# Two-layer transformer forward: quantised FFN, grouped-query attention, and top-6 mixture of experts

A Trainium2 kernel in raw Bass, and a series of changes to it. Each change is traced through the code, then its result is given.

Raw engine programs for SP, Pool, PE, ACT and DVE share SBUF buffers and the eight PSUM banks of `ps`, and only semaphores order one engine against another. Float32 operands are split into high and low float32r parts, and `three` sums three of their products. B is 4, and the split counts of nine per turn (`9 * i + 6 + h`) give G = 4, so `NSTEP` is 16. Attention is a software pipeline over (batch, head) steps: a prologue of trips k = 0 to 4, then trips k = 5 to 20 in each of NKV turns, with the stages after the query product trailing by their `LAG_` constants. In bank 7 PE accumulates the output projection of the four heads of a batch, DVE adds it into `x_sb` and raises `y_added`, and PE awaits that count before it opens the bank for the next batch.

## The inputs

The reference program's inputs, by name, type and shape:

~~~text
x: float32 [4, 256, 256]
itok_BxS_13_99985: int32 [4, 256]
ctx_2048: float32 [4, 256, 256]
mask_1xSxS2_ff0: float32 [1, 256, 256]
L0_ffn_w1: float32 [1024, 256]
L0_ffn_w2: float32 [256, 1024]
L1_xattn_Wq: float32 [256, 2048]
L1_xattn_bq: float32 [2048]
L1_xattn_Wk: float32 [256, 512]
L1_xattn_bk: float32 [512]
L1_xattn_Wv: float32 [256, 512]
L1_xattn_bv: float32 [512]
L1_xattn_Wo: float32 [2048, 256]
L1_xattn_qn_w: float32 [128]
L1_xattn_kn_w: float32 [128]
L1_ffn_gate_w: float32 [256, 32]
L1_ffn_wg: float32 [32, 256, 96]
L1_ffn_wu: float32 [32, 256, 96]
L1_ffn_wd: float32 [32, 96, 256]
L1_ffn_sg: float32 [256, 192]
L1_ffn_su: float32 [256, 192]
L1_ffn_sd: float32 [192, 256]
~~~

## The kernel

This version passes the check below. Parts that the changes do not touch are left out, as marked.

~~~python
from contextlib import ExitStack
import concourse.bass as bass
from concourse import mybir
F32 = mybir.dt.float32
F32R = mybir.dt.float32r
BF16 = mybir.dt.bfloat16
I32 = mybir.dt.int32
ALU = mybir.AluOpType
ACT = mybir.ActivationFunctionType
AX = mybir.AxisListType
P = 128
MAGIC = 12582912.0
def build_program(nc, x, itok, ctx_in, mask_in, w1, w2, Wq, bq, Wk, bk, Wv, bv, Wo, qn_w, kn_w,
                  gate_w, wg, wu, wd, sg, su, sd, out):
    B, S, D = x.shape
    T = B * S
    NT = T // P
    ND = D // P
    NE0 = ctx_in.shape[0]
    SPAN = 12500 // NE0
    FF = w1.shape[0]
    NF = FF // P
    HD = qn_w.shape[0]
    NKV = Wk.shape[1] // HD
    NH = Wq.shape[1] // HD
    G = NH // NKV
    NE, _, FE = wg.shape
    FS = sg.shape[1]
    TOPK = 6
    HALF = T // 2
    NHALF = 2
    LN_EPS, Q_EPS, RMS_EPS = 1e-5, 1e-5, 1e-6
    with ExitStack() as ctx:
        stacks = [ctx]
        def sb(name, shape, dt=F32):
            return stacks[-1].enter_context(nc.sbuf_tensor(name, shape, dt))
        def sem(name):
            return ctx.enter_context(nc.semaphore(name))
# ... lines 39 to 55 left out
        bqT = sb("bqT", [P, NH])
        bkv = sb("bkv", [P, 2, NKV * HD])
        knq = sb("knq", [P, HD])
        gw_r = sb("gw_r", [P, ND, NE])
        gw_h = sb("gw_h", [P, ND, NE], F32R)
        gw_l = sb("gw_l", [P, ND, NE], F32R)
        ps = ctx.enter_context(nc.psum_tensor("ps", [P, 8, 512], F32))
# ... lines 63 to 77 left out
        k_n = sb("k_n", [P, 2, HD])
        qnb = k_n[:, 0, :]
        kT_h = sb("kT_h", [P, B, S], F32R)
        kT_l = sb("kT_l", [P, B, S], F32R)
# ... lines 82 to 88 left out
        sc = sb("sc", [P, 2, 2, S])
        nmax = sb("nmax", [P, 2, 2])
        esum = sb("esum", [P, 2, 2])
        einv = sb("einv", [P, 2, 2])
# ... lines 93 to 130 left out
        EG = 4
        GF = EG * FE
        JT = GF // P
        NG = NE // EG
# ... lines 135 to 148 left out
        NS = 2
        FSH = FS // NS
# ... lines 151 to 162 left out
        yT = xn[:, :, :].rearrange("p a b -> p (a b)").rearrange("p (d t) -> p d t", d=ND)
        load = {n: sem("ld_" + n) for n in ("x0", "x1", "ctx", "itok", "w1", "w2", "small", "bkv", "knq", "mask", "gate",
                                            "wq", "wkv", "wo", "moe", "shared")}
        consts_made = sem("consts_made")
# ... lines 167 to 205 left out
        small_ready = sem("small_ready")
        knq_made = sem("knq_made")
        kv_split = sem("kv_split")
        wq_split = sem("wq_split")
# ... lines 210 to 220 left out
        q_ps = sem("q_ps")
        q_hi = sem("q_hi")
        q_squared = sem("q_squared")
        q_lo = sem("q_lo")
        q_ss = sem("q_ss")
# ... lines 226 to 239 left out
        y_done = sem("y_done")
        y_added = sem("y_added")
        wo_used = sem("wo_used")
        gw_split = sem("gw_split")
        shared_split = sem("shared_split")
        moe_split = sem("moe_split")
        sel_made = sem("sel_made")
        gate_ps = sem("gate_ps")
        gate_sig = sem("gate_sig")
# ... lines 249 to 270 left out
        XT_UNITS = NHALF * ND
        def three(pe, dst, wh, wl, vh, vl, start, stop, **kw):
            pe.matmul(dst, wh, vh, start=start, stop=False, **kw)
            pe.matmul(dst, wh, vl, start=False, stop=False, **kw)
            return pe.matmul(dst, wl, vh, start=False, stop=stop, **kw)
        block = ctx.enter_context(nc.Block())
        LAG_S, LAG_T, LAG_PV, LAG_WO = 1, 3, 4, 5
        LAG_EXP = 2
        NSTEP = B * G
        FIRST = LAG_WO
        UPG = JT * NHALF
        UNITS = 2 * UPG
        LAG_DOWN = 2
        def kv_batch(k):
            return (k + 3) // G if k % G == 1 else None
        @block.sync
        def _(sp):
            x_v = x.rearrange("b (t p) d -> p (b t) d", p=P)
            for n in range(NHALF):
                sp.dma_start(x_sb[:, n * NT // 2:(n + 1) * NT // 2, :],
                             x_v[:, n * NT // 2:(n + 1) * NT // 2, :]).then_inc(load[f"x{n}"], 16)
            sp.dma_start(ctx_sb[:, :, :], ctx_in.rearrange("b (t p) d -> p (b t) d", p=P)).then_inc(load["ctx"], 16)
            sp.dma_start(itok_sb[:, :], itok.rearrange("b s -> (b s)").unsqueeze(0).broadcast_to([P, T])).then_inc(load["itok"], 16)
            sp.dma_start(w1_sb[:, :, :], w1.rearrange("(t p) d -> p t d", p=P)).then_inc(load["w1"], 16)
            sp.dma_start(w2_sb[:, :, :], w2.rearrange("(t p) d -> p t d", p=P)).then_inc(load["w2"], 16)
            sp.dma_start(smalls[0:NH, :], bq.rearrange("(h d) -> h d", d=HD)).then_inc(load["small"], 16)
            sp.dma_start(smalls[NH:NH + 1, :], qn_w.unsqueeze(0)).then_inc(load["small"], 16)
            sp.dma_start(smalls[NH + 1:NH + 2, :], kn_w.unsqueeze(0)).then_inc(load["small"], 16)
            sp.dma_start(bkv[:, 0, :], bk.unsqueeze(0).broadcast_to([P, NKV * HD])).then_inc(load["bkv"], 16)
            sp.dma_start(bkv[:, 1, :], bv.unsqueeze(0).broadcast_to([P, NKV * HD])).then_inc(load["bkv"], 16)
            sp.dma_start(qnb, qn_w.unsqueeze(0).broadcast_to([P, HD])).then_inc(load["knq"], 16)
            sp.dma_start(knq[:, :], kn_w.unsqueeze(0).broadcast_to([P, HD])).then_inc(load["knq"], 16)
            sp.dma_start(mask_sb[:, :, :], mask_in[0].rearrange("(t p) k -> p t k", p=P)).then_inc(load["mask"], 16)
            sp.dma_start(gw_r[:, :, :], gate_w.rearrange("(t p) e -> p t e", p=P)).then_inc(load["gate"], 16)
            def load_heads(kv, after):
                if after:
                    sp.wait_ge(kv_split, kv)
                sp.dma_start(wkv_r[:, :, 0:HD], Wk.rearrange("(t p) n -> p t n", p=P)[:, :, bass.ds(kv * HD, HD)]).then_inc(load["wkv"], 16)
                sp.dma_start(wkv_r[:, :, HD:2 * HD], Wv.rearrange("(t p) n -> p t n", p=P)[:, :, bass.ds(kv * HD, HD)]).then_inc(load["wkv"], 16)
                if after:
                    sp.wait_ge(wq_split, kv * G)
                sp.dma_start(wq_r[:, :, :], Wq.rearrange("(t p) n -> p t n", p=P)[:, :, bass.ds(kv * G * HD, G * HD)]).then_inc(load["wq"], 16)
                if after:
                    sp.wait_ge(wo_split, kv * G)
                sp.dma_start(wo_r[:, :, :], Wo.rearrange("(h p) n -> p h n", p=P)[:, bass.ds(kv * G, G), :]).then_inc(load["wo"], 16)
            load_heads(0, False)
            with sp.Fori(1, NKV) as kv:
                load_heads(kv, True)
            sp.wait_ge(x2_ready, NT)
            for n, w in enumerate((sg, su)):
                sp.dma_start(sgu_r[:, n, :, :], w.rearrange("(t p) f -> p t f", p=P)).then_inc(load["shared"], 16)
            sp.dma_start(sd_r[:, :, :], sd.rearrange("(t p) d -> p t d", p=FSH)).then_inc(load["shared"], 16)
            wd_v = wd.rearrange("e f d -> (e f) d").rearrange("(j p) d -> p j d", p=P)
            def load_experts(g):
                for t in range(ND):
                    sp.dma_start(wg_r[:, t, :].rearrange("p (e f) -> p e f", f=FE),
                                 wg[bass.ds(g * EG, EG), t * P:(t + 1) * P, :].rearrange("e p f -> p e f")).then_inc(load["moe"], 16)
                    sp.dma_start(wu_r[:, t, :].rearrange("p (e f) -> p e f", f=FE),
                                 wu[bass.ds(g * EG, EG), t * P:(t + 1) * P, :].rearrange("e p f -> p e f")).then_inc(load["moe"], 16)
                sp.dma_start(wd_r[:, :, :], wd_v[:, bass.ds(g * JT, JT), :]).then_inc(load["moe"], 16)
# ... lines 331 to 339 left out
        def wait_alone(eng, semaphore, value, passed):
            eng.wait_ge(semaphore, value)
            if not isinstance(value, int):
                eng.sem_inc(passed, 1)
        def run_attention(eng, body):
            for k in range(FIRST):
                body(0, k, False)
            with eng.Fori(0, NKV - 1) as i:
                for k in range(FIRST, FIRST + NSTEP):
                    body(i, k, False)
            for k in range(FIRST, FIRST + NSTEP):
                body(NKV - 1, k, True)
        def run_experts(eng, body):
            for k in range(LAG_DOWN):
                body(0, k, False)
            with eng.Fori(0, NG // 2 - 1) as i:
                for k in range(LAG_DOWN, LAG_DOWN + UNITS):
                    body(i, k, False)
            for k in range(LAG_DOWN, LAG_DOWN + UNITS):
                body(NG // 2 - 1, k, True)
        @block.gpsimd
        def _(pool):
            step = [0]
            def link(ins):
                step[0] += 1
                ins.then_inc(pool_step, 1)
                pool.wait_ge(pool_step, step[0])
# ... lines 367 to 374 left out
            def norm_scale(n):
                pool.wait_ge(stat_ready, n + 1)
                pool.tensor_tensor(rstd[:, :], veps[:, :], neg_half[:, :], ALU.pow).then_inc(rstd_ready, 1)
# ... lines 378 to 381 left out
            for u in range(NE0 * ND * NHALF):
# ... lines 383 to 385 left out
                    pool.wait_ge(emask_made, 1)
                pool.tensor_tensor(m_t[:, u % 2, :], m_t[:, u % 2, :], emask[:, e, n * HALF:(n + 1) * HALF],
                                   ALU.mult).then_inc(masked, 1)
            def split(h, l, r, done):
                step[0] += 1
                pool.tensor_copy(h, r).then_inc(pool_step, 1)
                pool.wait_ge(pool_step, step[0])
                pool.tensor_tensor(l, r, h.bitcast(F32), ALU.subtract).then_inc(done, 1)
            pool.wait_ge(load["wkv"], 32)
            split(wkv_h[:, :, :], wkv_l[:, :, :], wkv_r[:, :, :], kv_split)
            pool.wait_ge(load["wq"], 16)
            for h in range(G):
                split(wq_h[:, :, h * HD:(h + 1) * HD], wq_l[:, :, h * HD:(h + 1) * HD],
                      wq_r[:, :, h * HD:(h + 1) * HD], wq_split)
            pool.wait_ge(load["wo"], 16)
            for h in range(G):
                split(wo_h[:, h, :], wo_l[:, h, :], wo_r[:, h, :], wo_split)
            pool.wait_ge(load["gate"], 16)
            split(gw_h[:, :, :], gw_l[:, :, :], gw_r[:, :, :], gw_split)
            pool.wait_ge(load["knq"], 32)
            pool.tensor_tensor(knq[:, :], knq[:, :], qnb, ALU.mult).then_inc(knq_made, 1)
            norm_scale(1)
            for t in range(NT):
                pool.wait_ge(h_round, t + 1)
                if t >= 2:
                    pool.wait_ge(hT_ps, t - 1)
                pool.tensor_scalar(h_q[:, t % 2, :], h_sb[:, t % 2, :], -MAGIC, None, ALU.add).then_inc(hq_ready, 1)
            norm_scale(2)
            def split_in_loop(h, l, r, done, value):
                pool.tensor_copy(h, r).then_inc(chain, 1)
                pool.wait_ge(chain, value)
                pool.tensor_tensor(l, r, h.bitcast(F32), ALU.subtract).then_inc(done, 1)
            def attention(i, k, last):
                def live(j):
                    return j >= 0 and not (last and j >= NSTEP)
                b = kv_batch(k - 1)
                b = 0 if k == 0 else b
                if b is not None and not (last and b >= B):
                    c = B * i + b
                    wait_alone(pool, kv_biased, c + 1, pool_waits)
                    pool.tensor_copy(v_h[:, b % B, :, :], kv_sb[:, :, HD:2 * HD]).then_inc(v_split, 1)
                    pool.wait_ge(v_split, 2 * c + 1)
                    pool.tensor_tensor(v_l[:, b % B, :, :], kv_sb[:, :, HD:2 * HD], v_h[:, b % B, :, :].bitcast(F32),
                                       ALU.subtract).then_inc(v_split, 1)
                    pool.wait_ge(k_ve_ready, c + 1)
                    pool.tensor_tensor(k_rs[:, :], k_ve[:, :], neg_half[:, 0:2], ALU.pow).then_inc(k_rs_ready, 1)
                j = k - LAG_S
                if live(j):
                    pool.wait_ge(q_ve_ready, NSTEP * i + j + 1)
                    pool.tensor_tensor(q_rs[:, j % 2, :], q_ve[:, j % 2, :], neg_half[:, 0:2], ALU.pow).then_inc(q_rs_ready, 1)
                j = k - LAG_EXP
                if live(j):
                    wait_alone(pool, s_inv, NSTEP * i + j + 1, pool_waits)
                    for t in range(2):
                        pool.tensor_scalar(sc[:, j % 2, t, :], sc[:, j % 2, t, :], einv[:, j % 2, t:t + 1], 1.0,
                                           ALU.mult, ALU.mult).then_inc(s_normed, 1)
                if last or k < FIRST:
                    return
                if k == 4 * (B - 1) - 3 + 1:
                    wait_alone(pool, load["wkv"], 32 * i + 64, pool_waits)
                    wait_alone(pool, kv_ps, B * i + B, pool_waits)
                    split_in_loop(wkv_h[:, :, :], wkv_l[:, :, :], wkv_r[:, :, :], kv_split, 9 * i + 1)
                h = k - (NSTEP - G + 1)
                if 0 <= h < G:
                    if h == 0:
                        wait_alone(pool, load["wq"], 16 * i + 32, pool_waits)
                    wait_alone(pool, q_ps, NSTEP * i + NSTEP - G + h + 1, pool_waits)
                    split_in_loop(wq_h[:, :, h * HD:(h + 1) * HD], wq_l[:, :, h * HD:(h + 1) * HD],
                                  wq_r[:, :, h * HD:(h + 1) * HD], wq_split, 9 * i + 2 + h)
                hs = [k - 18] if 18 <= k < 20 else [2, 3] if k == 20 else []
                for h in hs:
                    if h == 0:
                        wait_alone(pool, load["wo"], 16 * i + 32, pool_waits)
                    wait_alone(pool, wo_used, NSTEP * i + NSTEP - G + h + 1, pool_waits)
                    split_in_loop(wo_h[:, h, :], wo_l[:, h, :], wo_r[:, h, :], wo_split, 9 * i + 6 + h)
            run_attention(pool, attention)
            for part in range(3):
                s_v = sel[part * NE:(part + 1) * NE, :]
                link(pool.memset(s_v, 1.0))
                link(pool.affine_select(out=s_v, in_=s_v, compare_op=ALU.is_ge, fill=0.0, base=0,
                                        pattern=[[1, NE * FE]], channel_multiplier=-FE))
                last = pool.affine_select(out=s_v, in_=s_v, compare_op=ALU.is_ge, fill=0.0, base=FE - 1,
                                          pattern=[[-1, NE * FE]], channel_multiplier=FE)
                last.then_inc(sel_made, 1)
                pool.wait_ge(sel_made, part + 1)
            pool.wait_ge(load["shared"], 48)
            split(sgu_h[:, 0, :, :], sgu_l[:, 0, :, :], sgu_r[:, 0, :, :], shared_split)
            split(sgu_h[:, 1, :, :], sgu_l[:, 1, :, :], sgu_r[:, 1, :, :], shared_split)
            split(sd_h[:, :, :], sd_l[:, :, :], sd_r[:, :, :], shared_split)
            def split_group(g, slot, first):
                wait_alone(pool, load["moe"], (g + 1) * 16 * (2 * ND + 1), pool_waits)
                if not first:
                    wait_alone(pool, e_down, (g - 1) * UPG + NS * NHALF, pool_waits)
                n = 0
                parts = [(wg_h, wg_l, wg_r, t) for t in range(ND)] + [(wu_h, wu_l, wu_r, t) for t in range(ND)]
                for h, l, r, t in parts:
                    n += 1
                    pool.tensor_copy(h[:, slot, t, :], r[:, t, :]).then_inc(moe_chain, 1)
                    pool.wait_ge(moe_chain, g * 6 + n)
                    pool.tensor_tensor(l[:, slot, t, :], r[:, t, :], h[:, slot, t, :].bitcast(F32), ALU.subtract).then_inc(moe_split, 1)
                for a, b in ((0, 2), (2, JT)):
                    n += 1
                    pool.tensor_copy(wd_h[:, slot, a:b, :], wd_r[:, a:b, :]).then_inc(moe_chain, 1)
                    pool.wait_ge(moe_chain, g * 6 + n)
                    pool.tensor_tensor(wd_l[:, slot, a:b, :], wd_r[:, a:b, :], wd_h[:, slot, a:b, :].bitcast(F32), ALU.subtract).then_inc(moe_split, 1)
# ... lines 491 to 497 left out
        def _(pe):
            def to_feature_major(src, dst_sem, bank0, n, ready=None):
                for d in range(ND):
                    for t in range(NT // 2):
                        last = pe.transpose(ps[:, bank0 + ND * n + d, t * P:(t + 1) * P],
                                            src[:, n * NT // 2 + t, d * P:(d + 1) * P], ident[:, :])
                    last.then_inc(dst_sem, 1)
            def norm_transposes(m, bank0):
                for n in range(NHALF):
                    pe.wait_ge(xn_ready, m * NHALF + n + 1)
                    to_feature_major(xn, xT_ps, bank0, n)
# ... lines 509 to 567 left out
            def ffn_up(t):
                if t >= 2:
                    pe.wait_ge(h_ready, t - 1)
                for h in range(2):
                    for d in range(ND):
                        last = pe.matmul(ps[:, 2 * (t % 2) + h, :], xqT[:, d, t * P:(t + 1) * P],
                                         w1T[:, d, h * 512:(h + 1) * 512], start=(d == 0), stop=(d == ND - 1))
                last.then_inc(h_ps, 1)
            def ffn_transpose(t):
                pe.wait_ge(hq_ready, t + 1)
                if t >= 2:
                    pe.wait_ge(hT_ready, t - 1)
                for f in range(NF):
                    last = pe.transpose(psb[:, 4 + t % 2, f * P:(f + 1) * P], h_q[:, t % 2, f * P:(f + 1) * P], identb[:, :])
                last.then_inc(hT_ps, 1)
            def ffn_down(t):
                pe.wait_ge(hT_ready, t + 1)
                if t >= 2:
                    pe.wait_ge(x2_ready, t - 1)
                for f in range(NF):
                    last = pe.matmul(ps[:, 6 + t % 2, 0:D], hT[:, t % 2, f, :], w2T[:, f, :], start=(f == 0), stop=(f == NF - 1))
                last.then_inc(y_ps, 1)
# ... lines 590 to 598 left out
            def attention(i, k, last_turn):
                g = NSTEP * i
                def live(j):
                    return j >= 0 and not (last_turn and j >= NSTEP)
                j = k - LAG_T
                if live(j):
                    pe.wait_ge(s_normed, 2 * (g + j) + 2)
                    if k >= FIRST or j >= 2:
                        pe.wait_ge(pT_lo, g + j - 1)
                    for kt in range(2):
# ... lines 609 to 613 left out
                if live(j):
                    pe.wait_ge(q_squared, g + j + 1)
                    pe.wait_ge(q_lo, g + j + 1)
                    for t in range(2):
                        last = pe.matmul(ps[:, 0, S + t:S + t + 1], q_sq[:, t * P:(t + 1) * P], ones[:, 0:1], start=True, stop=True)
                    last.then_inc(q_ss, 1)
                    if k >= FIRST or j >= 2:
                        pe.wait_ge(s_scaled, g + j - 1)
                    b = j // G % B
# ... lines 623 to 629 left out
                if live(j):
                    b = j // G % B
                    pe.wait_ge(pT_lo, g + j + 1)
                    if j % G == 0:
                        pe.wait_ge(v_split, 2 * (B * i + j // G + 1))
                    if k >= FIRST or j >= 1:
                        pe.wait_ge(o_lo, g + j)
                    for kt in range(2):
# ... lines 638 to 641 left out
                if b is not None and not (last_turn and b >= B):
                    c = B * i + b
                    pe.wait_ge(kv_split, i + b // B + 1)
                    if not (k < FIRST and b == 0):
                        pe.wait_ge(kT_lo, c)
                    tok = (b % B) * S
# ... lines 648 to 653 left out
                j = k
                if live(j):
                    b, h = j // G % B, j % G
                    if j % G == j:
                        pe.wait_ge(wq_split, G * i + h + 1)
                    elif j >= NSTEP:
                        pe.wait_ge(wq_split, G * i + G + h + 1)
                    if k >= FIRST or j >= 1:
                        pe.wait_ge(q_ve_ready, g + j)
                    for d in range(ND):
                        last = three(pe, ps[:, 0, 0:S], wq_h[:, d, h * HD:(h + 1) * HD], wq_l[:, d, h * HD:(h + 1) * HD],
                                     xT_h[:, d, b * S:(b + 1) * S], xT_l[:, d, b * S:(b + 1) * S], d == 0, d == ND - 1)
                    last.then_inc(q_ps, 1)
                j = k - LAG_WO
                if live(j):
                    h = j % G
                    if j < G:
                        pe.wait_ge(wo_split, G * i + h + 1)
                    pe.wait_ge(o_lo, g + j + 1)
                    if h == 0:
                        pe.wait_ge(y_added, B * i + j // G)
                    for t in range(2):
                        last = three(pe, ps[:, 7, t * D:(t + 1) * D], oT_h[:, j % 2, t * P:(t + 1) * P],
                                     oT_l[:, j % 2, t * P:(t + 1) * P], wo_h[:, h, :], wo_l[:, h, :],
                                     h == 0 and t == 0, h == G - 1, skip_group_check=True)
                    last.then_inc(wo_used, 1)
                b = 0 if k == 0 else kv_batch(k - 1)
                if b is not None and not (last_turn and b >= B):
                    pe.wait_ge(k_normed, B * i + b + 1)
                    for t in range(2):
                        last = pe.transpose(ps[:, 1, t * P:(t + 1) * P], k_n[:, t, :], ident[:, :])
                    last.then_inc(kT_ps, 1)
            run_attention(pe, attention)
            norm_transposes(2, 0)
            pe.wait_ge(xT_lo, 3 * XT_UNITS)
            pe.wait_ge(gw_split, 1)
            for t in range(NT):
                for d in range(ND):
                    last = three(pe, ps[:, 0, t * NE:(t + 1) * NE], xT_h[:, d, t * P:(t + 1) * P], xT_l[:, d, t * P:(t + 1) * P],
                                 gw_h[:, d, :], gw_l[:, d, :], d == 0, d == ND - 1)
            last.then_inc(gate_ps, 1)
# ... lines 695 to 705 left out
            def shared_down(u):
                f, n = u // NHALF, u % NHALF
                pe.wait_ge(e_lo, u + 1)
                for d in range(ND):
                    last = three(pe, ps[:, 4 + ND * n + d, :], sd_h[:, f, d * P:(d + 1) * P], sd_l[:, f, d * P:(d + 1) * P],
                                 e_h[0:FSH, u % 3, :], e_l[0:FSH, u % 3, :], f == 0, False, skip_group_check=True)
                last.then_inc(e_down, 1)
            pe.wait_ge(shared_split, 3)
            SU = NS * NHALF
# ... lines 715 to 725 left out
            pe.wait_ge(cT_ready, 1)
            pe.wait_ge(sel_made, 3)
            def experts(i, k, last_turn):
                u0 = UNITS * i + SU
# ... lines 730 to 762 left out
        def _(act):
            act.wait_ge(consts_made, 1)
            def norm_high(m, bank0):
                for c in range(XT_UNITS):
                    n, d = c // ND, c % ND
                    act.wait_ge(xT_ps, m * XT_UNITS + c + 1)
                    act.activation(xT_h[:, d, n * HALF:(n + 1) * HALF], ps[:, bank0 + c, :], ACT.Copy).then_inc(xT_hi, 1)
# ... lines 770 to 781 left out
            def m_high(u):
                act.wait_ge(masked, u + 1)
                if u >= 3:
                    act.wait_ge(down_done, u - 2)
                act.activation(m_h[:, u % 3, :], m_t[:, u % 2, :], ACT.Copy).then_inc(m_hi, 1)
# ... lines 787 to 803 left out
            def hT_copy(t):
                act.wait_ge(hT_ps, t + 1)
                if t >= 2:
                    act.wait_ge(y_ps, t - 1)
                act.activation(hT[:, t % 2, :, :].rearrange("p a b -> p (a b)"), psb[:, 4 + t % 2, :], ACT.Copy).then_inc(hT_ready, 1)
# ... lines 809 to 820 left out
            def attention(i, k, last_turn):
                g = NSTEP * i
                def live(j):
                    return j >= 0 and not (last_turn and j >= NSTEP)
                j = k - LAG_T
                if live(j):
                    act.wait_ge(pT_ps, g + j + 1)
                    if k >= FIRST or j >= 2:
                        act.wait_ge(o_ps, g + j - 1)
                    act.activation(pT_h[:, j % 2, :, :].rearrange("p a b -> p (a b)"), ps[:, 4 + j % 2, :], ACT.Copy).then_inc(pT_hi, 1)
                j = k - LAG_EXP
                if live(j):
                    act.wait_ge(s_max, g + j + 1)
                    for t in range(2):
                        last = act.activation(sc[:, j % 2, t, :], sc[:, j % 2, t, :], ACT.Exp, bias=nmax[:, j % 2, t:t + 1],
                                              accum_out=esum[:, j % 2, t:t + 1])
                    last.then_inc(s_exp, 1)
                j = k - LAG_PV
                if live(j):
                    act.wait_ge(o_ps, g + j + 1)
                    if k >= FIRST:
                        act.wait_ge(wo_used, g + j - 1)
                    act.activation(oT_h[:, j % 2, :], ps[:, 6, 0:S], ACT.Copy).then_inc(o_hi, 1)
                b = 0 if k == 0 else kv_batch(k)
                if b is not None and not (last_turn and b >= B):
                    act.wait_ge(kv_biased, B * i + b + 1)
                    for t in range(2):
                        last = act.activation(k_sq[:, t, :], kv_sb[:, t, 0:HD], ACT.Square, accum_out=k_ss[:, t:t + 1])
                    last.then_inc(k_squared, 1)
                j = k
                if live(j):
                    b, h = j // G % B, j % G
                    if k >= FIRST or j >= 2:
                        wait_alone(act, s_ps, g + j - 1, act_waits)
                    wait_alone(act, q_ps, g + j + 1, act_waits)
                    head = G * i + h + G * (j // NSTEP)
                    act.activation(q_h[:, j % 2, :], ps[:, 0, 0:S], ACT.Identity, bias=bqT[:, bass.ds(head, 1)]).then_inc(q_hi, 1)
                    if k >= FIRST or j >= 1:
                        wait_alone(act, q_ss, g + j, act_waits)
                    act.activation(q_sq[:, :], ps[:, 0, 0:S], ACT.Square, bias=bqT[:, bass.ds(head, 1)]).then_inc(q_squared, 1)
                b = 0 if k == 0 else kv_batch(k - 1)
                if b is not None and not (last_turn and b >= B):
                    act.wait_ge(kT_ps, B * i + b + 1)
                    act.activation(kT_h[:, b % B, :], ps[:, 1, 0:S], ACT.Copy).then_inc(kT_hi, 1)
# ... lines 865 to 868 left out
            SU = NS * NHALF
# ... lines 870 to 900 left out
        def _(dve):
            step = [0]
            def link(ins):
                step[0] += 1
                ins.then_inc(dve_step, 1)
                dve.wait_ge(dve_step, step[0])
            def stats(t):
                return dve.bn_stats(stat6[:, t, :], x_sb[:, t, :])
            def norm_stats():
                for t in range(NT):
                    last = dve.bn_aggr(mv[:, t, :], stat6[:, t, :])
                link(last)
                dve.tensor_scalar(veps[:, :], mv[:, :, 1], LN_EPS, None, ALU.add).then_inc(stat_ready, 1)
            def norm(n, signal):
                dve.wait_ge(rstd_ready, n + 1)
                for t in range(NT):
                    last = dve.tensor_scalar(xn[:, t, :], x_sb[:, t, :], mv[:, t, 0:1], rstd[:, t:t + 1],
                                             ALU.subtract, ALU.mult)
                    if signal and t % (NT // 2) == NT // 2 - 1:
                        last.then_inc(xn_ready, 1)
                return last
            def norm_low(m, bank0):
                for c in range(XT_UNITS):
                    n, d = c // ND, c % ND
                    tok = slice(n * HALF, (n + 1) * HALF)
                    dve.wait_ge(xT_hi, m * XT_UNITS + c + 1)
                    dve.tensor_tensor(xT_l[:, d, tok], ps[:, bank0 + c, :], xT_h[:, d, tok].bitcast(F32),
                                      ALU.subtract).then_inc(xT_lo, 1)
# ... lines 929 to 951 left out
            dve.wait_ge(wss_ps, 1)
            dve.tensor_scalar(wme[:, :], ps[:, 0, 0:2], 1.0 / (FF * D), Q_EPS, ALU.mult, ALU.max).then_inc(wme_ready, 1)
            w1f = w1_sb[:, :, :].rearrange("p a b -> p (a b)")
            w2f = w2_sb[:, :, :].rearrange("p a b -> p (a b)")
            w1qf = w1_q[:, :, :].rearrange("p a b -> p (a b)")
            w2qf = w2_q[:, :, :].rearrange("p a b -> p (a b)")
            def quantise_weights(n):
# ... lines 959 to 965 left out
                if op == 0:
                    last = dve.tensor_scalar(w[:, c], w[:, c], wrms[:, m:m + 1], 1.0, ALU.mult, ALU.min)
                elif op == 1:
                    last = dve.tensor_scalar(w[:, c], w[:, c], -1.0, MAGIC, ALU.max, ALU.add)
# ... lines 970 to 973 left out
            def gate_unit(u):
                dve.wait_ge(silu_done, u + 1)
                if u >= 2:
                    dve.wait_ge(m_lo, u - 1)
                dve.tensor_tensor(m_t[:, u % 2, :], m_s[:, u % 2, :], ps[:, u % 4, :], ALU.mult).then_inc(gated, 1)
            def low_unit(u):
                dve.wait_ge(m_hi, u + 1)
                dve.tensor_tensor(m_l[:, u % 3, :], m_t[:, u % 2, :], m_h[:, u % 3, :].bitcast(F32),
                                  ALU.subtract).then_inc(m_lo, 1)
# ... lines 983 to 1000 left out
            link(dve.reciprocal(arec[:, :], amax[:, :]))
            link(dve.tensor_scalar(ascl[:, :], arec[:, :], 127.0, None, ALU.mult))
            dve.tensor_scalar(adeq[:, :], amax[:, :], 1.0 / 127.0, wirms[:, 0:1], ALU.mult, ALU.mult).then_inc(act_scale_ready, 1)
            for t in range(NT):
                last = dve.tensor_scalar(xn[:, t, :], xn[:, t, :], ascl[:, t:t + 1], 127.0, ALU.mult, ALU.min)
            link(last)
            link(dve.tensor_scalar(xn[:, :, :], xn[:, :, :], -128.0, MAGIC, ALU.max, ALU.add))
# ... lines 1008 to 1011 left out
            def ffn_out(t):
                dve.wait_ge(y_ps, t + 1)
                dve.scalar_tensor_tensor(out=x_sb[:, t, :], in0=ps[:, 6 + t % 2, 0:D], scalar=hdeq[:, t:t + 1],
                                         in1=x_sb[:, t, :], op0=ALU.mult, op1=ALU.add).then_inc(x2_ready, 1)
            for t in range(NT):
                one = slice(t, t + 1)
                dve.wait_ge(h_ready, t + 1)
                link(dve.tensor_reduce(hmax[:, one], h_sb[:, t % 2, :], AX.X, ALU.max, apply_absolute_value=True))
                link(dve.tensor_scalar(hmax[:, one], hmax[:, one], Q_EPS, None, ALU.max))
                link(dve.reciprocal(hrec[:, one], hmax[:, one]))
                link(dve.tensor_scalar(hscl[:, one], hrec[:, one], 127.0, None, ALU.mult))
                dve.tensor_scalar(hdeq[:, one], hmax[:, one], 1.0 / 127.0, wirms[:, 1:2], ALU.mult, ALU.mult)
                link(dve.tensor_scalar(h_sb[:, t % 2, :], h_sb[:, t % 2, :], hscl[:, one], 127.0, ALU.mult, ALU.min))
                dve.tensor_scalar(h_sb[:, t % 2, :], h_sb[:, t % 2, :], -128.0, MAGIC, ALU.max, ALU.add).then_inc(h_round, 1)
                if t >= 2:
                    ffn_out(t - 2)
            for t in range(NT - 2, NT):
                ffn_out(t)
            dve.wait_ge(x2_ready, NT)
            for t in range(NT):
                last = stats(t)
            link(last)
            norm_stats()
            norm(2, True)
            norm_low(1, 0)
            dve.wait_ge(load["mask"], 16)
            dve.wait_ge(load["bkv"], 32)
            dve.wait_ge(knq_made, 1)
            def attention(i, k, last_turn):
                g = NSTEP * i
                def live(j):
                    return j >= 0 and not (last_turn and j >= NSTEP)
                j = k - LAG_S
                if live(j):
                    dve.wait_ge(q_ss, g + j + 1)
                    dve.tensor_scalar(q_ve[:, j % 2, :], ps[:, 0, S:S + 2], HD * RMS_EPS, None, ALU.add).then_inc(q_ve_ready, 1)
                j = k - LAG_EXP
                if live(j):
                    dve.wait_ge(s_exp, g + j + 1)
                    dve.reciprocal(einv[:, j % 2, :], esum[:, j % 2, :]).then_inc(s_inv, 1)
                j = k - LAG_T
                if live(j):
                    dve.wait_ge(pT_hi, g + j + 1)
                    dve.tensor_tensor(pT_l[:, j % 2, :, :].rearrange("p a b -> p (a b)"), ps[:, 4 + j % 2, :],
                                      pT_h[:, j % 2, :, :].rearrange("p a b -> p (a b)").bitcast(F32), ALU.subtract).then_inc(pT_lo, 1)
                j = k - LAG_PV
                if live(j):
                    dve.wait_ge(o_hi, g + j + 1)
                    dve.tensor_tensor(oT_l[:, j % 2, :], ps[:, 6, 0:S], oT_h[:, j % 2, :].bitcast(F32), ALU.subtract).then_inc(o_lo, 1)
                j = k - LAG_S
                if live(j):
                    dve.wait_ge(s_ps, g + j + 1)
                    dve.wait_ge(q_rs_ready, g + j + 1)
                    if k >= FIRST or j >= 2:
                        dve.wait_ge(pT_ps, g + j - 1)
                    for t in range(2):
                        last = dve.scalar_tensor_tensor(out=sc[:, j % 2, t, :], in0=ps[:, 2 + j % 2, t * S:(t + 1) * S],
                                                        scalar=q_rs[:, j % 2, t:t + 1], in1=mask_sb[:, t, :],
                                                        op0=ALU.mult, op1=ALU.add)
                    last.then_inc(s_scaled, 1)
                    dve.wait_ge(s_scaled, g + j + 1)
                    dve.tensor_reduce(nmax[:, j % 2, :], sc[:, j % 2, :, :], AX.X, ALU.max, negate=True).then_inc(s_max, 1)
                b = 0 if k == 0 else kv_batch(k)
                if b is not None and not (last_turn and b >= B):
                    c = B * i + b
                    dve.wait_ge(kv_ps, c + 1)
                    if k > 0:
                        dve.wait_ge(v_split, 2 * c)
                    for t in range(2):
                        last = dve.tensor_tensor(kv_sb[:, t, :].rearrange("p (a h) -> p a h", a=2),
                                                 ps[:, 1, t * 2 * HD:(t + 1) * 2 * HD].rearrange("p (a h) -> p a h", a=2),
                                                 bkv[:, :, bass.ds((i + b // B) * HD, HD)], ALU.add)
                    last.then_inc(kv_biased, 1)
                    dve.wait_ge(k_squared, c + 1)
                    dve.tensor_scalar(k_ve[:, :], k_ss[:, :], 1.0 / HD, RMS_EPS, ALU.mult, ALU.add).then_inc(k_ve_ready, 1)
                j = k
                if live(j):
                    head = G * i + j % G + G * (j // NSTEP)
                    dve.wait_ge(q_squared, g + j + 1)
                    dve.scalar_tensor_tensor(out=q_l[:, j % 2, :], in0=ps[:, 0, 0:S], scalar=bqT[:, bass.ds(head, 1)],
                                             in1=q_h[:, j % 2, :].bitcast(F32), op0=ALU.add, op1=ALU.subtract).then_inc(q_lo, 1)
                j = k - LAG_WO
                if live(j) and j % G == G - 1:
                    b = j // G
                    dve.wait_ge(wo_used, g + j + 1)
                    xb = x_sb[:, 2 * b:2 * b + 2, :].rearrange("p a b -> p (a b)")
                    dve.tensor_tensor(xb, xb, ps[:, 7, :], ALU.add).then_inc(y_added, 1)
                b = 0 if k == 0 else kv_batch(k - 1)
                if b is not None and not (last_turn and b >= B):
                    c = B * i + b
                    dve.wait_ge(k_rs_ready, c + 1)
                    if k > 0:
                        dve.wait_ge(kT_ps, c)
                    for t in range(2):
                        last = dve.scalar_tensor_tensor(out=k_n[:, t, :], in0=kv_sb[:, t, 0:HD], scalar=k_rs[:, t:t + 1],
                                                        in1=knq[:, :], op0=ALU.mult, op1=ALU.mult)
                    last.then_inc(k_normed, 1)
                    dve.wait_ge(kT_hi, c + 1)
                    dve.tensor_tensor(kT_l[:, b % B, :], ps[:, 1, 0:S], kT_h[:, b % B, :].bitcast(F32), ALU.subtract).then_inc(kT_lo, 1)
            run_attention(dve, attention)
            dve.wait_ge(y_added, B * NKV)
            for t in range(NT):
                last = stats(t)
            link(last)
            norm_stats()
            norm(3, True)
            norm_low(2, 0)
            dve.memset(gs[:, :, NE:NE + 2], -1.0)
            dve.wait_ge(gate_sig, 1)
            for t in range(NT):
                last = dve.max(gtop[:, t, :], gs[:, t, 0:NE])
            link(last)
            link(dve.tensor_reduce(gsum[:, :], gtop[:, :, 0:TOPK], AX.X, ALU.add))
            link(dve.memset(gtop[:, :, TOPK:8], -1.0))
            for t in range(NT):
                last = dve.match_replace(out=grep[:, t, :], in_to_replace=gtop[:, t, :], in_values=gs[:, t, :], imm_value=0.0)
            link(dve.tensor_scalar(gsum[:, :], gsum[:, :], 1e-20, None, ALU.add))
            link(dve.reciprocal(grec[:, :], gsum[:, :]))
            link(dve.tensor_tensor(gc[:, :, :], gs[:, :, 0:NE], grep[:, :, 0:NE], ALU.subtract))
            link(dve.tensor_tensor(gc[:, :, :], gc[:, :, :], grec[:, :].unsqueeze(2).broadcast_to([P, NT, NE]), ALU.mult))
            for part in range(3):
                last = dve.tensor_copy(gparts[:, :, part, :], gc[:, :, :])
                if part < 2:
                    link(last)
                    link(dve.tensor_tensor(gc[:, :, :], gc[:, :, :], gparts[:, :, part, :], ALU.subtract))
            last.then_inc(parts_ready, 1)
            SU = NS * NHALF
            for u in range(SU + 1):
# ... lines 1140 to 1144 left out
                if u < SU:
                    dve.wait_ge(e_silu, u + 1)
                    dve.wait_ge(eu_ps, u + 1)
                    dve.tensor_tensor(e_s[0:FSH, u % 2, :], e_s[0:FSH, u % 2, :], ps[0:FSH, 2 * (u % 2) + 1, :],
                                      ALU.mult).then_inc(e_comb, 1)
            def experts(i, k, last_turn):
                u0 = UNITS * i + SU
# ... lines 1152 to 1155 left out
                if not (last_turn and k >= UNITS):
                    dve.wait_ge(e_silu, u0 + k + 1)
                    dve.wait_ge(eu_ps, u0 + k + 1)
                    dve.tensor_tensor(e_s[:, k % 2, :], e_s[:, k % 2, :], ps[:, 2 * (k % 2) + 1, :], ALU.mult).then_inc(e_mult, 1)
                    dve.wait_ge(e_mult, UNITS * i + k + 1)
                    dve.wait_ge(ec_ps, UNITS * i + k + 1)
                    dve.tensor_tensor(e_s[:, k % 2, :], e_s[:, k % 2, :], ps[:, 2 * (k % 2), :], ALU.mult).then_inc(e_comb, 1)
            run_experts(dve, experts)
            for n in range(NT // 2):
# ... lines 1165 to 1167 left out
_INS = ['x', 'itok_BxS_13_99985', 'ctx_2048', 'mask_1xSxS2_ff0', 'L0_ffn_w1', 'L0_ffn_w2', 'L1_xattn_Wq', 'L1_xattn_bq',
        'L1_xattn_Wk', 'L1_xattn_bk', 'L1_xattn_Wv', 'L1_xattn_bv', 'L1_xattn_Wo', 'L1_xattn_qn_w', 'L1_xattn_kn_w',
        'L1_ffn_gate_w', 'L1_ffn_wg', 'L1_ffn_wu', 'L1_ffn_wd', 'L1_ffn_sg', 'L1_ffn_su', 'L1_ffn_sd']
_OUTS = [((4, 256, 256), 'float32')]
def kernel(**inputs):
# ... lines 1173 to 1178 left out
    for name in _INS:
        a = _np.ascontiguousarray(inputs[name])
        arrays[f"in_{name}_dram"] = a
        args.append(nc.dram_tensor(f"in_{name}_dram", a.shape, _mybir.dt.from_np(a.dtype), kind="ExternalInput").ap())
    for i, (shape, dtype) in enumerate(_OUTS):
        dt = _mybir.dt.from_np(_np.dtype(dtype))
        args.append(nc.dram_tensor(f"out_{i}_dram", shape, dt, kind="ExternalOutput").ap())
# ... lines 1186 to 1189 left out
~~~

## The check

Each version is built for the chip and then run in the instruction-level simulator with its race detector on. The run must end, and the outputs must be finite and agree with the reference within bounds. A version can fail by a data race (a PSUM bank conflict among them), a semaphore race, a deadlock, NaN or inf, wrong values, a read of memory that it has not written, or a refusal by the build. The simulator fills memory that was never written with NaN and refuses most reads of bytes that still belong to an earlier tile.

## Change 1, to the kernel above

~~~diff
--- before.py
+++ after.py
@@ -403,7 +403,7 @@
             pool.wait_ge(load["gate"], 16)
             split(gw_h[:, :, :], gw_l[:, :, :], gw_r[:, :, :], gw_split)
             pool.wait_ge(load["knq"], 32)
-            pool.tensor_tensor(knq[:, :], knq[:, :], qnb, ALU.mult).then_inc(knq_made, 1)
+            pool.tensor_tensor(knq[:, :], knq[:, :], qnb[:, :], ALU.mult).then_inc(knq_made, 1)
             norm_scale(1)
             for t in range(NT):
                 pool.wait_ge(h_round, t + 1)
@@ -671,7 +671,7 @@
                         pe.wait_ge(wo_split, G * i + h + 1)
                     pe.wait_ge(o_lo, g + j + 1)
                     if h == 0:
-                        pe.wait_ge(y_added, B * i + j // G)
+                        pe.wait_ge(y_added, B * i + j // G + 1)
                     for t in range(2):
                         last = three(pe, ps[:, 7, t * D:(t + 1) * D], oT_h[:, j % 2, t * P:(t + 1) * P],
                                      oT_l[:, j % 2, t * P:(t + 1) * P], wo_h[:, h, :], wo_l[:, h, :],
@@ -838,8 +838,6 @@
                 j = k - LAG_PV
                 if live(j):
                     act.wait_ge(o_ps, g + j + 1)
-                    if k >= FIRST:
-                        act.wait_ge(wo_used, g + j - 1)
                     act.activation(oT_h[:, j % 2, :], ps[:, 6, 0:S], ACT.Copy).then_inc(o_hi, 1)
                 b = 0 if k == 0 else kv_batch(k)
                 if b is not None and not (last_turn and b >= B):
@@ -1037,6 +1035,7 @@
             dve.wait_ge(load["mask"], 16)
             dve.wait_ge(load["bkv"], 32)
             dve.wait_ge(knq_made, 1)
+            dve.memset(nmax[:, :, :], 0.0).then_inc(y_added, 1)
             def attention(i, k, last_turn):
                 g = NSTEP * i
                 def live(j):
@@ -1109,7 +1108,7 @@
                     dve.wait_ge(kT_hi, c + 1)
                     dve.tensor_tensor(kT_l[:, b % B, :], ps[:, 1, 0:S], kT_h[:, b % B, :].bitcast(F32), ALU.subtract).then_inc(kT_lo, 1)
             run_attention(dve, attention)
-            dve.wait_ge(y_added, B * NKV)
+            dve.wait_ge(y_added, B * NKV + 1)
             for t in range(NT):
                 last = stats(t)
             link(last)
~~~

The change slices `qnb` explicitly, drops the ACT wait on `wo_used` before the `oT_h` copy, adds a DVE memset of `nmax` that increments `y_added`, and raises both `y_added` waits by one. Two things are to be checked: whether every `y_added` wait still stands for the same number of finished `x_sb` additions, and whether `o_ps` alone orders each `oT_h` write after the `wo_used` matmuls reading that slot.

DVE raises `y_added` at the new `dve.memset(nmax[:, :, :], 0.0)`, ahead of `run_attention`, and once per attention addition into `x_sb`. Its queue is FIFO, so the count is one plus the finished additions. PE's wait `B * i + j // G + 1` before batch n, counted over all turns, is n + 1 and stands for n additions; the first asks for 1, which the memset alone supplies. The closing wait, `B * NKV + 1`, stands for all B * NKV additions. Both rows of `nmax` are rewritten by the `tensor_reduce` on the same queue before ACT reads them behind `s_max`.

ACT copies step j into `oT_h[:, j % 2, :]` once `o_ps` is `g + j + 1`. PE runs the value product of step j in trip j + 4 (`LAG_PV`), and the projection of step j - 2, the slot's last reader, in trip j + 3 (`LAG_WO` is 5). The Trainium skill, "TensorE: Matmul & The Clock Gate", has matmuls complete in program order, so `o_ps` covers that reader. `qnb[:, :]` selects all of `qnb`.

Verdict: it passes the check.

Result: the version passed the check.

## Change 2, to the kernel above

~~~diff
--- before.py
+++ after.py
@@ -838,8 +838,6 @@
                 j = k - LAG_PV
                 if live(j):
                     act.wait_ge(o_ps, g + j + 1)
-                    if k >= FIRST:
-                        act.wait_ge(wo_used, g + j - 1)
                     act.activation(oT_h[:, j % 2, :], ps[:, 6, 0:S], ACT.Copy).then_inc(o_hi, 1)
                 b = 0 if k == 0 else kv_batch(k)
                 if b is not None and not (last_turn and b >= B):
~~~

The change removes the ACT wait on `wo_used` that preceded the copy of `ps[:, 6, 0:S]` into `oT_h`. Two things are to be checked: whether `o_ps` at `g + j + 1` implies that the output-projection matmuls of step `j - 2` have finished reading `oT_h[:, j % 2, :]`, and whether the DVE write of `oT_l` in the same slot stays ordered after those matmuls.

ACT's copy of step j targets `oT_h[:, j % 2, :]`, last read by the `three` calls of step j - 2. It still waits for `o_ps` at `g + j + 1`, the value product of step j. PE runs that product in trip j + 4 and the projection of step j - 2 in trip (j - 2) + 5 = j + 3. For step 5 these are trips 9 and 8. Across a turn's edge, step 1 in trip 5 follows step 15 of the previous turn, projected in its trip 20. PE matmuls start and complete in program order, so the count that releases ACT is raised only after the projection has finished. The removed count, `g + j - 1`, named that same projection and had always been reached.

DVE writes `oT_l[:, j % 2, :]` after `dve.wait_ge(o_hi, g + j + 1)`, and `o_hi` is raised by ACT's copy of step j. The chain is projection j - 2, value product j, `o_ps`, ACT copy, `o_hi`, DVE write. Both halves of the slot stay ordered behind their reader.

Verdict: it passes the check.

Result: the version passed the check.

## Change 3, on top of change 1

~~~diff
--- before.py
+++ after.py
@@ -403,7 +403,7 @@
             pool.wait_ge(load["gate"], 16)
             split(gw_h[:, :, :], gw_l[:, :, :], gw_r[:, :, :], gw_split)
             pool.wait_ge(load["knq"], 32)
-            pool.tensor_tensor(knq[:, :], knq[:, :], qnb[:, :], ALU.mult).then_inc(knq_made, 1)
+            pool.tensor_tensor(knq[:, :], knq[:, :], qnb, ALU.mult).then_inc(knq_made, 1)
             norm_scale(1)
             for t in range(NT):
                 pool.wait_ge(h_round, t + 1)
@@ -838,6 +838,8 @@
                 j = k - LAG_PV
                 if live(j):
                     act.wait_ge(o_ps, g + j + 1)
+                    if k >= FIRST:
+                        act.wait_ge(wo_used, g + j - 1)
                     act.activation(oT_h[:, j % 2, :], ps[:, 6, 0:S], ACT.Copy).then_inc(o_hi, 1)
                 b = 0 if k == 0 else kv_batch(k)
                 if b is not None and not (last_turn and b >= B):
~~~

The change passes `qnb` without a further slice to the Pool multiply into `knq`, and puts back the ACT wait on `wo_used` before the `oT_h` copy. Two things are to be checked: whether PE can always reach the awaited `wo_used` count, given its raised `y_added` wait, without needing the ACT copy held behind it, and whether `qnb` names the same elements as `qnb[:, :]`.

The restored wait asks `wo_used` for `g + j - 1`, the projections through step j - 2. The line above it already awaits `o_ps` at `g + j + 1`. PE issues projection j - 2 in trip j + 3 and value product j in trip j + 4, and its matmuls complete in program order, so the count is there when ACT arrives.

That projection waits for `o_lo` at `g + j - 1`, which rests on ACT's copy of step j - 2 and not of step j. Where it opens a batch it also waits for `y_added`. For step 4 of turn 0 that is 2: the memset and the addition of steps 0 to 3. DVE makes this addition in trip 8, where the newest `o_hi` it has needed is step 4's, while the copy held behind projection 4 is step 6's. No circle closes.

`qnb` is `k_n[:, 0, :]`, a view of P by HD; slicing both dimensions fully selects the same elements. Pool reads it after `load["knq"]` reaches 32, both loads of 16.

Verdict: it passes the check.

Result: the version passed the check.
